# A change to a kernel

A Trainium2 kernel in raw Bass. Each change is traced through the code before it is run; then its result is given, and at the end why.

## The inputs

From the reference program:

~~~python
kernel_name = 'mk_prb_d2_jaxref_r4_c51c51'
~~~

The reference program's inputs, by name, type and shape:

~~~text
L0_attn_x: float32 [4, 2048, 256]
L0_attn_causal_mask: bool [1, 1, 512, 512]
L0_attn_W_qkv: float32 [256, 768]
L0_attn_W_out: float32 [256, 256]
L0_ffn_weight: float32 [256, 256]
L0_ffn_alpha: float32 [1]
L0_ffn_bias: float32 [256]
L1_attn_Wq: float32 [256, 256]
L1_attn_bq: float32 [256]
L1_attn_Wk: float32 [256, 64]
L1_attn_bk: float32 [64]
L1_attn_Wv: float32 [256, 64]
L1_attn_bv: float32 [64]
L1_attn_Wo: float32 [256, 256]
L1_attn_bo: float32 [256]
L1_ffn_gate_w: float32 [256, 8]
L1_ffn_Wu: float32 [8, 256, 64]
L1_ffn_Wv: float32 [8, 256, 64]
L1_ffn_Wo: float32 [8, 64, 256]
~~~

## The kernel

This version passes the check below. Parts that the changes do not touch are left out, as marked.

~~~python
from contextlib import ExitStack
import concourse.bass as bass
from concourse import mybir
F32 = mybir.dt.float32
BF16 = mybir.dt.bfloat16
U32 = mybir.dt.uint32
ALU = mybir.AluOpType
ACT = mybir.ActivationFunctionType
AX_X = mybir.AxisListType.X
P = 128
B, S, D = 4, 2048, 256
H, HD = 16, 16
KV = 4
G = H // KV
E, R = 8, 64
ER = E * R
C = D // P
TILES = S // P
W = 2
PAIRS = TILES // W
QB = 512
QT = S // QB
RB = QB // P
KC = S // P
UNITS = QT * KV * G
SUBS = KC * G
PARTS = 6
ROWS = PARTS * HD
MROW = ROWS
HB = 32
QKV1 = D + 2 * KV * HD
EPS_LN = 1e-5
EPS_DEN = 1e-6
LOADS = 17
CONSTS = 9
def two_layers(nc, x, W_qkv, W_out, W_tern, alpha, bias0, Wq, bq, Wk, bk, Wv, bv, Wo, bo, gate_w, Wu, Wve, Woe, out):
    ctx = ExitStack()
    with ctx:
        def sb(name, shape, dt=F32):
            return ctx.enter_context(nc.sbuf_tensor(name, shape, dt))
        def sem(name):
            return ctx.enter_context(nc.semaphore(name))
        bank = [ctx.enter_context(nc.psum_tensor(f"bank{i}", [P, 512], F32)) for i in range(8)]
        wqkv = sb("wqkv", [P, C, 3 * D])
        wout0 = sb("wout0", [P, C, D])
        tern_t = sb("tern_t", [P, C, D])
        w1 = sb("w1", [P, C, QKV1 + E])
        wu = sb("wu", [P, C, ER])
        wve = sb("wve", [P, C, ER])
        wout1 = sb("wout1", [P, C, D])
        woe = sb("woe", [P, ER // P, D])
        bias0_row = sb("bias0_row", [P, D])
        bo_row = sb("bo_row", [P, D])
        bias1_row = sb("bias1_row", [P, QKV1 + E])
        minus_half = sb("minus_half", [P, 1])
        minus_one = sb("minus_one", [P, RB])
        eps_ln = sb("eps_ln", [P, 1])
        carry = sb("carry", [P, 2 * W])
        carry_v = sb("carry_v", [P, 1])
        spare = sb("spare", [P, 13])
        eps_rows = sb("eps_rows", [P, 1])
        alpha_col = sb("alpha_col", [P, 1])
        ones = sb("ones", [P, P])
        tsum = sb("tsum", [P, 1])
        delta = sb("delta", [P, 2])
        ident = sb("ident", [P, P])
# ... lines 67 to 70 left out
        expert_no = sb("expert_no", [P, E])
# ... lines 72 to 75 left out
        def per_tile(name, shape, dt=F32):
            return [sb(f"{name}{j}", shape, dt) for j in range(W)]
        xin = per_tile("xin", [P, D])
        x1 = per_tile("x1", [P, D])
        st6 = per_tile("st6", [P, 6])
        mv = per_tile("mv", [P, 2])
        rstd = per_tile("rstd", [P, 1])
        xn = per_tile("xn", [P, D])
        xnT = per_tile("xnT", [P, C, P])
        phiqT = per_tile("phiqT", [P, C, P])
        phik = per_tile("phik", [P, C, P])
# ... lines 87 to 91 left out
        xn2T = per_tile("xn2T", [P, C, P])
        qkv = per_tile("qkv", [P, QKV1 + E])
        top8 = per_tile("top8", [P, 8])
        top8i = per_tile("top8i", [P, 8], U32)
        top8f = per_tile("top8f", [P, 8])
        gt = per_tile("gt", [P, 8])
        rden = per_tile("rden", [P, H])
        g1 = per_tile("g1", [P, E])
        g2 = per_tile("g2", [P, E])
        phikT = [xn[j][:].rearrange("p (c q) -> p c q", c=C) for j in range(W)]
# ... lines 102 to 108 left out
        NQK = D + KV * HD
# ... lines 110 to 131 left out
        s_x_in = [sem(f"s_x_in{j}") for j in range(W)]
        s_st_out = [sem(f"s_st_out{j}") for j in range(W)]
        def bk_(j, i):
            return bank[4 * j + i][:]
        S_BANK, MX_BANK, O_BANK, MISC_BANK = (0, 1), (2, 3, 4, 5), 6, 7
        AV_AFTER, MAXIMA_AFTER = 1, ((0,), (), (), (1, 2, 3))
        OUT_AT, TURN_AT, PROJ_AT, SHIFT_AT = 1, (3, 4), (7, 8, 9, 11), (2, 6, 10, 14)
        PROBS_RING, S_RING, MX_RING, UNIT_RING = 2, 2, 4, 2
        LEAD = G + 1
        BU = KV * G
        def unit_at(rel, qt):
            return (rel // G) % KV, rel % G, qt + rel // BU
        def tile_numbers(eng, b, p):
            return [eng.snap(b * TILES + p * W + (j + 1)) for j in range(W)]
# ... lines 146 to 186 left out
        def _(pool):
# ... lines 188 to 222 left out
            pool.wait_ge(s["w_all"], 16 * LOADS)
            with pool.Fori(0, B) as b:
                g.memset(state[0][:], 0.0).then_inc(s["state"], 1)
                with pool.Fori(0, PAIRS) as p:
                    n = tile_numbers(pool, b, p)
                    tile0 = pool.snap(p * W)
                    for j in range(W):
                        pool.wait_ge(s["mv"], n[j])
                        g.tensor_tensor(rstd[j][:], mv[j][:, 1:2], eps_ln[:], ALU.add).then_inc(s["veps"], 1)
                    for j in range(W):
                        pool.wait_ge(s["veps"], n[j])
                        g.tensor_tensor(rstd[j][:], rstd[j][:], minus_half[:], ALU.pow).then_inc(s["rstd"], 1)
                    for j in range(W):
                        pool.wait_ge(s["xn"], n[j])
                        g.tensor_tensor(x1[j][:], xin[j][:], bias0_row[:], ALU.add).then_inc(s["xb"], 1)
                    for half in range(C):
                        for j in range(W):
                            if half == 0:
                                pool.wait_ge(s["phiq"], n[j])
                            else:
                                pool.wait_ge(s["at_ps"], (n[0] - 1) * 4 + (2 * j + 2))
                            g.tensor_tensor(phiqx3[j], phiqT[j][:, half, :].unsqueeze(1).broadcast_to([P, 8, P]),
                                            head_rows[:].unsqueeze(2).broadcast_to([P, 8, P]), ALU.mult
# ... lines 246 to 250 left out
                    pool.wait_ge(s["ot_ps"], n[0])
                    g.tensor_tensor(state[0][:], state[1][:], osb[1][:], ALU.add).then_inc(s["state"], 1)
                    for j in range(W):
                        pool.wait_ge(s["mv2"], n[j])
                        g.tensor_tensor(rstd[j][:], mv[j][:, 1:2], eps_ln[:], ALU.add).then_inc(s["veps2"], 1)
                    for j in range(W):
                        pool.wait_ge(s["veps2"], n[j])
                        g.tensor_tensor(rstd[j][:], rstd[j][:], minus_half[:], ALU.pow).then_inc(s["rstd2"], 1)
                    for j in range(W):
                        pool.wait_ge(s["xn2"], n[j])
                        g.tensor_tensor(x1[j][:], x1[j][:], bo_row[:], ALU.add).then_inc(s["x1b"], 1)
                    for j in range(W):
# ... lines 263 to 279 left out
                        pool.wait_ge(s["gw"], n[j])
                        sv = su[j].rearrange("p (e r) -> p e r", e=E)
                        g.tensor_tensor(sv, sv, g1[j][:].unsqueeze(2).broadcast_to([P, E, R]), ALU.mult).then_inc(s["sg"], 1)
                def shift(unit, i):
                    u1 = pool.snap(unit + 1)
                    pool.wait_ge(s["mmax"], u1)
                    pool.wait_ge(s["mT_ps"], u1)
                    g.tensor_tensor(mtok[i][:, :, 0:1], mmax[i][:].unsqueeze(2), minus_one[:].unsqueeze(2), ALU.mult).then_inc(s["m1"], 1)
                    pool.wait_ge(s["m1"], u1)
                    g.tensor_tensor(mrest[:].unsqueeze(2), mmax[i][:].unsqueeze(2), mtok[i][:, :, 0:1], ALU.add
                                    ).then_inc(s["mrest"], 1)
                    pool.wait_ge(s["mrest"], u1)
                    g.tensor_tensor(mtok[i][:, :, 1:2], mrest[:].unsqueeze(2), minus_one[:].unsqueeze(2), ALU.mult).then_inc(s["m2"], 1)
                def block_pool(qt, last):
                    base = (b * QT + qt) * BU
                    for rel in range(LEAD, LEAD + BU):
                        if not (last and rel >= BU):
                            shift(base + rel, rel % 2)
# ... lines 298 to 303 left out
        def _(act):
# ... lines 305 to 307 left out
            act.wait_ge(s["const"], CONSTS)
            act.wait_ge(s["eps_rows"], 1)
            with act.Fori(0, B) as b:
                with act.Fori(0, PAIRS) as p:
                    n = tile_numbers(act, b, p)
                    for j in range(W):
                        act.wait_ge(s["xnT_ps"], n[j])
                        a.activation(xnT[j][:], bk_(j, 0)[:, 0:D].rearrange("p (c q) -> p c q", c=C), ACT.Copy
                                     ).then_inc(s["xnT"], 1)
                    for j in range(W):
                        act.wait_ge(s["q_ps"], n[j])
                        a.activation(phiqT[j][:], bk_(j, 1)[:, 0:D].rearrange("p (c q) -> p c q", c=C), ACT.Relu, scale=-1.0
                                     ).then_inc(s["negq"], 1)
# ... lines 321 to 326 left out
                        a.activation(phik[j][:], phik[j][:], ACT.Exp, scale=-1.0).then_inc(s["expk"], 1)
                        a.activation(vaug[j][:, :, 0:HD], bk_(j, 2)[:, D:2 * D].rearrange("p (h d) -> p h d", d=HD), ACT.Copy
                                     ).then_inc(s["vaug"], 1)
                    for j in range(W):
                        act.wait_ge(s["phikT_ps"], n[j])
                        a.activation(phikT[j], bk_(j, 0)[:, 0:D].rearrange("p (c q) -> p c q", c=C), ACT.Copy
                                     ).then_inc(s["phikT"], 1)
                    for j in range(W):
                        act.wait_ge(s["ot_ps"], n[j])
# ... lines 336 to 342 left out
                        act.wait_ge(s["xn2T_ps"], n[j])
                        a.activation(xn2T[j][:], bk_(j, 1)[:, 0:D].rearrange("p (c q) -> p c q", c=C), ACT.Copy
                                     ).then_inc(s["xn2T"], 1)
                    for j in range(W):
                        act.wait_ge(s["u_ps"], n[j])
                        a.activation(eu[j], bk_(j, 3), ACT.Tanh, scale=0.5).then_inc(s["tu"], 1)
                    for j in range(W):
# ... lines 350 to 356 left out
                    for j in range(W):
                        act.wait_ge(s["dv"], n[j])
                        a.activation(gt[j][:, 1:2], gt[j][:, 0:1], ACT.Exp).then_inc(s["edv"], 1)
                    for j in range(W):
                        act.wait_ge(s["sT_ps"], n[j])
                        a.activation(sT[j], bk_(j, 3).rearrange("p (c q) -> p c q", q=P), ACT.Copy).then_inc(s["sT"], 1)
                def shift_rows(unit, g, h, qt):
                    act.wait_ge(s["mT_ps"], unit + (1 + UNIT_RING))
                    a.activation(qaug[MROW:P, G * g + h, bass.ds(qt * QB, QB)],
                                 bank[MISC_BANK][MROW:P, 0:QB // 2].bitcast(BF16), ACT.Copy).then_inc(s["mT"], 1)
                def turn(blk, half):
                    act.wait_ge(s["turn_ps"], blk * 2 + (half + 1))
                    a.activation(on1T[:, 2 * half:2 * half + 2, :, :],
                                 bank[MISC_BANK][:].rearrange("p (r c q) -> p r c q", r=2, c=C), ACT.Copy).then_inc(s["turn"], 1)
# ... lines 371 to 402 left out
        def _(dve):
# ... lines 404 to 426 left out
            dve.wait_ge(s["const"], CONSTS)
            v.reduce_sum(eps_rows[:], eps_pick[:], AX_X).then_inc(s["eps_rows"], 1)
            v.memset(spare[:, 0:1], 0.0).then_inc(s["xb"], W)
            v.memset(spare[:, 1:2], 0.0).then_inc(s["probs"], S_RING)
            v.memset(spare[:, 2:3], 0.0).then_inc(s["av"], PROBS_RING)
            v.memset(spare[:, 3:4], 0.0).then_inc(s["mx"], MX_RING)
            v.memset(spare[:, 4:5], 0.0).then_inc(s["m2"], UNIT_RING)
# ... lines 434 to 438 left out
            for j in range(W):
                v.memset(spare[:, 6 + j:7 + j], 0.0).then_inc(s_st_out[j], 16)
            dve.wait_ge(s["w_all"], 16 * LOADS)
            def norm(j, n, src, k):
                sfx = "" if k == 1 else "2"
                return sfx
            with dve.Fori(0, B) as b:
                with dve.Fori(0, PAIRS) as p:
                    n = tile_numbers(dve, b, p)
                    pair = dve.snap(b * PAIRS + p + 1)
                    tok = [dve.snap(p * (W * P) + j * P) for j in range(W)]
                    def layer_norm(src, st, m, r, done, ready):
                        for j in range(W):
                            ready(j)
                            v.bn_stats(st6[j][:], src[j][:]).then_inc(s[st], 1)
                        dve.wait_ge(s[st], n[W - 1])
                        v.memset(carry_v[:], 0.0)
                        for j in range(W):
                            v.bn_aggr(mv[j][:], st6[j][:]).then_inc(s[m], 1)
                        for j in range(W):
                            dve.wait_ge(s[r], n[j])
                            v.tensor_scalar(xn[j][:], src[j][:], mv[j][:, 0:1], rstd[j][:], ALU.subtract, ALU.mult
                                            ).then_inc(s[done], 1)
                    for j in range(W):
                        dve.wait_ge(s_st_out[j], (b * (TILES // W) + 1) * 16)
                    layer_norm(xin, "st", "mv", "rstd", "xn", lambda j: dve.wait_ge(s_x_in[j], pair * 16))
                    for j in range(W):
                        dve.wait_ge(s["expq"], n[j])
                        v.scalar_tensor_tensor(out=phiqT[j][:].rearrange("p c q -> p (c q)"), in0=bk_(j, 1)[:, 0:D], scalar=1.0,
# ... lines 468 to 471 left out
                        v.scalar_tensor_tensor(out=phik[j][:].rearrange("p c q -> p (c q)"), in0=bk_(j, 2)[:, 0:D], scalar=1.0,
                                               in1=phik[j][:].rearrange("p c q -> p (c q)"), op0=ALU.add, op1=ALU.max
                                               ).then_inc(s["phik"], 1)
                    for j in range(W):
                        dve.wait_ge(s["u0_ps"], n[j])
                        v.tensor_tensor(osb[j][:].rearrange("p (c h e) -> p c h e", c=C, h=8),
                                        bk_(j, 3).rearrange("p (c h e) -> p c h e", c=C, h=8),
# ... lines 479 to 488 left out
                        dve.wait_ge(s["den_ps"], n[j])
                        o = bk_(j, 2).rearrange("p (h e) -> p h e", e=HB)
                        v.reciprocal(rden[j][:].unsqueeze(2), o[:, :, HD:HD + 1]).then_inc(s["rden"], 1)
                    for j in range(W):
                        dve.wait_ge(s["rden"], n[j])
                        v.tensor_tensor(on0[j], bk_(j, 2).rearrange("p (h e) -> p h e", e=HB)[:, :, 0:HD],
                                        rden[j][:].unsqueeze(2).broadcast_to([P, H, HD]), ALU.mult).then_inc(s["on"], 1)
                    for j in range(W):
                        dve.wait_ge(s["y0_ps"], n[j])
                        dve.wait_ge(s["xb"], n[j] + W)
                        v.tensor_tensor(x1[j][:], x1[j][:], bk_(j, 0)[:, 0:D], ALU.add).then_inc(s["x1"], 1)
                    layer_norm(x1, "st2", "mv2", "rstd2", "xn2", lambda j: dve.wait_ge(s["x1"], n[j]))
                    for j in range(W):
                        dve.wait_ge(s["prj_ps"], n[j])
                        v.tensor_tensor(qkv[j][:], bk_(j, 2)[:, 0:QKV1 + E], bias1_row[:], ALU.add).then_inc(s["qkv"], 1)
# ... lines 504 to 524 left out
                        v.tensor_copy(top8f[j][:], top8i[j][:]).then_inc(s["topf"], 1)
# ... lines 526 to 530 left out
                        dve.wait_ge(s["edv"], n[j])
                        v.tensor_scalar(gt[j][:, 2:3], gt[j][:, 1:2], 1.0, 2.0, ALU.add, ALU.mult).then_inc(s["gsum"], 1)
                    for j in range(W):
                        dve.wait_ge(s["ve_ps"], n[j])
                        dve.wait_ge(s["su"], n[j])
                        v.tensor_tensor(su[j], su[j], bk_(j, 0), ALU.mult).then_inc(s["sv"], 1)
                    for j in range(W):
                        dve.wait_ge(s["gsum"], n[j])
                        v.reciprocal(gt[j][:, 3:4], gt[j][:, 2:3]).then_inc(s["w1st"], 1)
                    for j in range(W):
                        dve.wait_ge(s["w1st"], n[j])
                        v.tensor_tensor(gt[j][:, 4:5], gt[j][:, 3:4], gt[j][:, 1:2], ALU.mult).then_inc(s["w2nd"], 1)
# ... lines 543 to 551 left out
                        dve.wait_ge(s["g1"], n[j])
                        dve.wait_ge(s["g2"], n[j])
                        v.tensor_tensor(g1[j][:], g1[j][:], g2[j][:], ALU.add).then_inc(s["gw"], 1)
                    for j in range(W):
                        dve.wait_ge(s["qa_ps"], n[j])
                        v.tensor_copy(qaug[0:ROWS, 0:8, bass.ds(tok[j], P)],
                                      bk_(j, 1).bitcast(BF16).rearrange("p (h q) -> p h q", h=8)[0:ROWS]).then_inc(s["qa"], 1)
# ... lines 559 to 568 left out
                        dve.wait_ge(s["x1b"], n[j])
                        v.tensor_tensor(xres[:, bass.ds(p * W + j, 1), :], x1[j][:].unsqueeze(1),
                                        bk_(j, 0)[:, 0:D].unsqueeze(1), ALU.add).then_inc(s["xres"], 1)
                def maxima(first, i, k):
                    dve.wait_ge(s["mx_ps"], first + (k + 1))
                    v.reduce_max(mx[i][:, k // 4, k % 4:k % 4 + 1], bank[MX_BANK[k % MX_RING]][:], AX_X).then_inc(s["mx"], 1)
                def unit_maximum(unit, first, i):
                    dve.wait_ge(s["mx"], first + (16 + MX_RING))
                    dve.wait_ge(s["m2"], unit + 1)
                    v.reduce_max(mmax[i][:], mx[i][:], AX_X).then_inc(s["mmax"], 1)
                def normalize(grp, g):
                    o = bank[MISC_BANK][:].rearrange("p (r h e) -> p r h e", r=RB, h=G)
                    dve.wait_ge(s["out_ps"], grp + 1)
                    v.reciprocal(rden1[:].unsqueeze(3), o[:, :, :, HD:HD + 1]).then_inc(s["rden1"], 1)
                    dve.wait_ge(s["rden1"], grp + 1)
                    v.tensor_tensor(on1.rearrange("p r (h g d) -> p r h g d", h=G, g=KV)[:, :, :, g, :], o[:, :, :, 0:HD],
                                    rden1[:].unsqueeze(3).broadcast_to([P, RB, G, HD]), ALU.mult).then_inc(s["on1"], 1)
                def projected(qt, r):
                    dve.wait_ge(s["y_ps"], b * TILES + qt * RB + (r + 1))
                    dve.wait_ge(s_st_out[r % W], (b * (TILES // W) + qt * (RB // W) + (r // W + 1)) * 16)
                    v.tensor_tensor(ytile[r % W][:].unsqueeze(1), xres[:, bass.ds(qt * RB + r, 1), :],
                                    bank[MISC_BANK][:, 0:D].unsqueeze(1), ALU.add).then_inc(s["y"], 1)
# ... lines 591 to 620 left out
        def _(pe):
# ... lines 622 to 633 left out
            pe.wait_ge(s["tern"], 1)
            pe.wait_ge(s["k_rows"], 2)
            with pe.Fori(0, B) as b:
                with pe.Fori(0, PAIRS) as p:
                    n = tile_numbers(pe, b, p)
                    for j in range(W):
                        pe.wait_ge(s["xn"], n[j])
                        for c in range(C):
                            last = t.transpose(bk_(j, 0)[:, c * P:(c + 1) * P], xn[j][:, c * P:(c + 1) * P], ident[:])
                        last.then_inc(s["xnT_ps"], 1)
                    for j in range(W):
                        pe.wait_ge(s["xnT"], n[j])
                        for m in range(C):
                            for c in range(C):
                                last = mm(bk_(j, 1)[:, m * P:(m + 1) * P], wqkv[:, c, m * P:(m + 1) * P], xnT[j][:, c, :],
                                          start=c == 0, stop=c == C - 1)
                        last.then_inc(s["q_ps"], 1)
                        for c in range(C):
                            last = mm(bk_(j, 2), xnT[j][:, c, :], wqkv[:, c, D:3 * D], start=c == 0, stop=c == C - 1)
                        last.then_inc(s["kv_ps"], 1)
                    for j in range(W):
                        pe.wait_ge(s["phik"], n[j])
                        for c in range(C):
                            last = t.transpose(bk_(j, 0)[:, c * P:(c + 1) * P], phik[j][:, c, :], ident[:])
                        last.then_inc(s["phikT_ps"], 1)
                        pe.wait_ge(s["vaug"], n[j])
                        for c in range(C):
# ... lines 661 to 663 left out
                    for half in range(C):
                        for j in range(W):
                            pe.wait_ge(s["phikT"], n[j])
                            pe.wait_ge(s["phiqx"], (n[j] - (j + 1)) * 2 + (half * W + j + 1))
                            for q in (2 * half, 2 * half + 1):
                                if q == 3:
                                    pe.wait_ge(s["um"], n[j])
                                mm(bk_(j, (1, 2, 0, 3)[q]), phikT[j][:, half, :],
                                   phiqx[j][:, (q % 2) * 512:(q % 2 + 1) * 512], start=True, stop=True).then_inc(s["at_ps"], 1)
# ... lines 673 to 685 left out
                        for g in range(KV):
                            last = t.transpose(bk_(j, 2)[:, g * P:(g + 1) * P], osb[j][:, g * P:(g + 1) * P], ident[:])
                        last.then_inc(s["den_ps"], 1)
                    for j in range(W):
                        pe.wait_ge(s["on"], n[j])
                        for c in range(C):
                            last = t.transpose(bk_(j, 1)[:, c * P:(c + 1) * P], am[j][:, c * P:(c + 1) * P], ident[:])
                        last.then_inc(s["onT_ps"], 1)
                    for j in range(W):
                        for c in range(C):
                            mm(bk_(j, 0)[:, 0:D], xnT[j][:, c, :], tern_t[:, c, :], start=c == 0, stop=False)
                        pe.wait_ge(s["onT"], n[j])
                        for c in range(C):
                            last = mm(bk_(j, 0)[:, 0:D], on0T[j][:, c, :], wout0[:, c, :], start=False, stop=c == C - 1)
# ... lines 700 to 707 left out
                        for c in range(C):
                            last = mm(bk_(j, 2)[:, 0:QKV1 + E], xn2T[j][:, c, :], w1[:, c, :], start=c == 0, stop=c == C - 1)
                        last.then_inc(s["prj_ps"], 1)
                    for j in range(W):
                        for w, dst, sm in ((wu, 3, "u_ps"), (wve, 0, "ve_ps")):
                            for c in range(C):
                                last = mm(bk_(j, dst), xn2T[j][:, c, :], w[:, c, :], start=c == 0, stop=c == C - 1)
                            last.then_inc(s[sm], 1)
                    def to_rows(j, bank_, tok, heads):
                        dst = bk_(j, bank_).bitcast(BF16)
                        for i, h in enumerate(heads):
                            last = t.transpose(dst[0:ROWS, i * P:(i + 1) * P], tok[j][:, h, 0:PARTS, :].rearrange("p s d -> p (s d)"),
                                               ident_b[:])
                        return last
                    for j in range(W):
                        pe.wait_ge(s["qtok_a"], n[j])
                        pe.wait_ge(s["qtok_p"], n[j] * 2)
                        to_rows(j, 1, qtok, range(0, 8)).then_inc(s["qa_ps"], 1)
                        pe.wait_ge(s["part0"], n[j])
                        to_rows(j, 2, qtok, range(8, 16)).then_inc(s["qb_ps"], 1)
                    for j in range(W):
# ... lines 729 to 738 left out
                        for c in range(ER // P):
                            last = mm(bk_(j, 0)[:, 0:D], sT[j][:, c, :], woe[:, c, :], start=c == 0, stop=c == ER // P - 1)
                        last.then_inc(s["y1_ps"], 1)
                def maxima(first, gg, h, qt, k):
                    pe.wait_ge(s["mx"], first + (k + 1))
                    mm(bank[MX_BANK[k % MX_RING]][:], qaug[0:ROWS, G * gg + h, bass.ds(qt * QB + (k // 4) * P, P)],
                       kaug[0:ROWS, gg, (k % 4) * 512:(k % 4 + 1) * 512], start=True, stop=True).then_inc(s["mx_ps"], 1)
                def shift_rows(unit, i):
                    pe.wait_ge(s["m2"], unit + (1 + UNIT_RING))
                    pe.wait_ge(s["mT"], unit + 1)
                    for r in range(RB):
                        last = t.transpose(bank[MISC_BANK][MROW:P, r * (P // 2):(r + 1) * (P // 2)].bitcast(BF16), mtok[i][:, r, :],
                                           ident_b[:])
                    last.then_inc(s["mT_ps"], 1)
                def to_queries(grp):
                    pe.wait_ge(s["osb1"], grp + 2)
                    pe.wait_ge(s["on1"], grp + 1)
                    for r in range(RB):
                        last = t.transpose(bank[MISC_BANK][:, r * P:(r + 1) * P], osb1[:, r * P:(r + 1) * P], ident[:])
                    last.then_inc(s["out_ps"], 1)
                def turn(blk, half, units):
                    pe.wait_ge(s["on1"], (blk + 1) * KV + 1)
                    if half == 0:
                        pe.wait_ge(s["mT"], units + 1)
                    else:
                        pe.wait_ge(s["turn"], blk * 2 + 1)
                    for r in range(2):
                        for c in range(C):
                            last = t.transpose(bank[MISC_BANK][:, (C * r + c) * P:(C * r + c + 1) * P],
                                               on1[:, 2 * half + r, c * P:(c + 1) * P], ident[:])
                    last.then_inc(s["turn_ps"], 1)
                def project(blk, r, units):
                    pe.wait_ge(s["turn"], blk * 2 + 2)
                    pe.wait_ge(s["y"], blk * RB + (r + 1))
                    pe.wait_ge(s["mT"], units + 1)
                    for c in range(C):
                        last = mm(bank[MISC_BANK][:, 0:D], on1T[:, r, c, :], wout1[:, c, :], start=c == 0, stop=c == C - 1)
                    last.then_inc(s["y_ps"], 1)
# ... lines 777 to 780 left out
                    def weighted(first, g, kc):
                        pe.wait_ge(s["probs"], first + (G * (kc + 1) + S_RING))
                        for h in range(G):
                            last = mm(bank[O_BANK][HB * h:HB * (h + 1), :], v1[:, kc, g, :], probs[(G * kc + h) % (2 * G)],
                                      start=kc == 0, stop=kc == KC - 1, skip_group_check=True)
                        last.then_inc(s["av"], 1)
# ... lines 787 to 842 left out
_INS = ["L0_attn_x", "L0_attn_W_qkv", "L0_attn_W_out", "L0_ffn_weight", "L0_ffn_alpha", "L0_ffn_bias",
        "L1_attn_Wq", "L1_attn_bq", "L1_attn_Wk", "L1_attn_bk", "L1_attn_Wv", "L1_attn_bv", "L1_attn_Wo", "L1_attn_bo",
        "L1_ffn_gate_w", "L1_ffn_Wu", "L1_ffn_Wv", "L1_ffn_Wo"]
def kernel(**inputs):
# ... lines 847 to 852 left out
    for name in _INS:
        a = _np.ascontiguousarray(inputs[name])
        arrays[f"in_{name}_dram"] = a
        args.append(nc.dram_tensor(f"in_{name}_dram", a.shape, _mybir.dt.from_np(a.dtype), kind="ExternalInput").ap())
    args.append(nc.dram_tensor("out_0_dram", (B, S, D), _mybir.dt.float32, kind="ExternalOutput").ap())
# ... lines 858 to 861 left out
~~~

## The check

Each version is built for the chip and then run in the instruction-level simulator with its race detector on. The run must end, and the outputs must be finite and agree with the reference within bounds. A version can fail by a data race, a semaphore race, a deadlock, NaN or inf, wrong values, a read of memory that it has not written, or a refusal by the build. The simulator fills memory that was never written with NaN and refuses most reads of bytes that still belong to an earlier tile. The race detector takes semaphore waits and drains, with what follows from them, as order. Queue order serves between TensorE's matmuls and transposes, except in the row-tile case below; on another engine it does not order a compute instruction's write after an earlier compute instruction's read, whatever the distance. It also counts as data races, when nothing orders them, two engines on one PSUM bank and 32-partition quadrant, reads included; two matmuls from different row tiles of one tiling mode into one bank and quadrant; and two Pool instructions in which different Q7 cores both read or both write the same 16 partitions, the cores being counted from each operand's start partition. A wait on an engine's compute instruction covers its earlier compute instructions. Most reads of SBUF or PSUM bytes last written under another tensor's name are refused, padding included.

## Change 1, to the kernel above

~~~diff
--- before.py
+++ after.py
@@ -57,7 +57,7 @@
         eps_ln = sb("eps_ln", [P, 1])
         carry = sb("carry", [P, 2 * W])
         carry_v = sb("carry_v", [P, 1])
-        spare = sb("spare", [P, 13])
+        spare = sb("spare", [P, 14])
         eps_rows = sb("eps_rows", [P, 1])
         alpha_col = sb("alpha_col", [P, 1])
         ones = sb("ones", [P, P])
@@ -223,22 +223,21 @@
             pool.wait_ge(s["w_all"], 16 * LOADS)
             with pool.Fori(0, B) as b:
                 g.memset(state[0][:], 0.0).then_inc(s["state"], 1)
-                with pool.Fori(0, PAIRS) as p:
+                def front_pool(n):
+                    for j in range(W):
+                        pool.wait_ge(s["mv"], n[j])
+                        g.tensor_tensor(rstd[j][:], mv[j][:, 1:2], eps_ln[:], ALU.add).then_inc(s["veps"], 1)
+                    for j in range(W):
+                        pool.wait_ge(s["veps"], n[j])
+                        g.tensor_tensor(rstd[j][:], rstd[j][:], minus_half[:], ALU.pow).then_inc(s["rstd"], 1)
+                def rest_pool(p, more):
                     n = tile_numbers(pool, b, p)
                     tile0 = pool.snap(p * W)
-                    for j in range(W):
-                        pool.wait_ge(s["mv"], n[j])
-                        g.tensor_tensor(rstd[j][:], mv[j][:, 1:2], eps_ln[:], ALU.add).then_inc(s["veps"], 1)
-                    for j in range(W):
-                        pool.wait_ge(s["veps"], n[j])
-                        g.tensor_tensor(rstd[j][:], rstd[j][:], minus_half[:], ALU.pow).then_inc(s["rstd"], 1)
-                    for j in range(W):
-                        pool.wait_ge(s["xn"], n[j])
-                        g.tensor_tensor(x1[j][:], xin[j][:], bias0_row[:], ALU.add).then_inc(s["xb"], 1)
                     for half in range(C):
                         for j in range(W):
                             if half == 0:
                                 pool.wait_ge(s["phiq"], n[j])
+                                pool.wait_ge(s["kt"], n[j])
                             else:
                                 pool.wait_ge(s["at_ps"], (n[0] - 1) * 4 + (2 * j + 2))
                             g.tensor_tensor(phiqx3[j], phiqT[j][:, half, :].unsqueeze(1).broadcast_to([P, 8, P]),
@@ -251,11 +250,14 @@
                     pool.wait_ge(s["ot_ps"], n[0])
                     g.tensor_tensor(state[0][:], state[1][:], osb[1][:], ALU.add).then_inc(s["state"], 1)
                     for j in range(W):
+                        g.tensor_tensor(x1[j][:], xin[j][:], bias0_row[:], ALU.add).then_inc(s["xb"], 1)
+                    for j in range(W):
                         pool.wait_ge(s["mv2"], n[j])
                         g.tensor_tensor(rstd[j][:], mv[j][:, 1:2], eps_ln[:], ALU.add).then_inc(s["veps2"], 1)
-                    for j in range(W):
                         pool.wait_ge(s["veps2"], n[j])
                         g.tensor_tensor(rstd[j][:], rstd[j][:], minus_half[:], ALU.pow).then_inc(s["rstd2"], 1)
+                    if more:
+                        front_pool(tile_numbers(pool, b, p + 1))
                     for j in range(W):
                         pool.wait_ge(s["xn2"], n[j])
                         g.tensor_tensor(x1[j][:], x1[j][:], bo_row[:], ALU.add).then_inc(s["x1b"], 1)
@@ -280,6 +282,10 @@
                         pool.wait_ge(s["gw"], n[j])
                         sv = su[j].rearrange("p (e r) -> p e r", e=E)
                         g.tensor_tensor(sv, sv, g1[j][:].unsqueeze(2).broadcast_to([P, E, R]), ALU.mult).then_inc(s["sg"], 1)
+                front_pool(tile_numbers(pool, b, 0))
+                with pool.Fori(0, PAIRS - 1) as p:
+                    rest_pool(p, True)
+                rest_pool(PAIRS - 1, False)
                 def shift(unit, i):
                     u1 = pool.snap(unit + 1)
                     pool.wait_ge(s["mmax"], u1)
@@ -308,12 +314,12 @@
             act.wait_ge(s["const"], CONSTS)
             act.wait_ge(s["eps_rows"], 1)
             with act.Fori(0, B) as b:
-                with act.Fori(0, PAIRS) as p:
-                    n = tile_numbers(act, b, p)
+                def copy_x(n):
                     for j in range(W):
                         act.wait_ge(s["xnT_ps"], n[j])
                         a.activation(xnT[j][:], bk_(j, 0)[:, 0:D].rearrange("p (c q) -> p c q", c=C), ACT.Copy
                                      ).then_inc(s["xnT"], 1)
+                def phi(n):
                     for j in range(W):
                         act.wait_ge(s["q_ps"], n[j])
                         a.activation(phiqT[j][:], bk_(j, 1)[:, 0:D].rearrange("p (c q) -> p c q", c=C), ACT.Relu, scale=-1.0
@@ -327,6 +333,8 @@
                         a.activation(phik[j][:], phik[j][:], ACT.Exp, scale=-1.0).then_inc(s["expk"], 1)
                         a.activation(vaug[j][:, :, 0:HD], bk_(j, 2)[:, D:2 * D].rearrange("p (h d) -> p h d", d=HD), ACT.Copy
                                      ).then_inc(s["vaug"], 1)
+                def rest_act(p, more):
+                    n = tile_numbers(act, b, p)
                     for j in range(W):
                         act.wait_ge(s["phikT_ps"], n[j])
                         a.activation(phikT[j], bk_(j, 0)[:, 0:D].rearrange("p (c q) -> p c q", c=C), ACT.Copy
@@ -343,6 +351,9 @@
                         act.wait_ge(s["xn2T_ps"], n[j])
                         a.activation(xn2T[j][:], bk_(j, 1)[:, 0:D].rearrange("p (c q) -> p c q", c=C), ACT.Copy
                                      ).then_inc(s["xn2T"], 1)
+                    if more:
+                        following = tile_numbers(act, b, p + 1)
+                        copy_x(following)
                     for j in range(W):
                         act.wait_ge(s["u_ps"], n[j])
                         a.activation(eu[j], bk_(j, 3), ACT.Tanh, scale=0.5).then_inc(s["tu"], 1)
@@ -357,9 +368,17 @@
                     for j in range(W):
                         act.wait_ge(s["dv"], n[j])
                         a.activation(gt[j][:, 1:2], gt[j][:, 0:1], ACT.Exp).then_inc(s["edv"], 1)
+                    if more:
+                        phi(following)
                     for j in range(W):
                         act.wait_ge(s["sT_ps"], n[j])
                         a.activation(sT[j], bk_(j, 3).rearrange("p (c q) -> p c q", q=P), ACT.Copy).then_inc(s["sT"], 1)
+                n0 = tile_numbers(act, b, 0)
+                copy_x(n0)
+                phi(n0)
+                with act.Fori(0, PAIRS - 1) as p:
+                    rest_act(p, True)
+                rest_act(PAIRS - 1, False)
                 def shift_rows(unit, g, h, qt):
                     act.wait_ge(s["mT_ps"], unit + (1 + UNIT_RING))
                     a.activation(qaug[MROW:P, G * g + h, bass.ds(qt * QB, QB)],
@@ -427,6 +446,8 @@
             dve.wait_ge(s["const"], CONSTS)
             v.reduce_sum(eps_rows[:], eps_pick[:], AX_X).then_inc(s["eps_rows"], 1)
             v.memset(spare[:, 0:1], 0.0).then_inc(s["xb"], W)
+            v.memset(spare[:, 12:13], 0.0).then_inc(s["kt"], W)
+            v.memset(spare[:, 13:14], 0.0).then_inc(s["qb"], W)
             v.memset(spare[:, 1:2], 0.0).then_inc(s["probs"], S_RING)
             v.memset(spare[:, 2:3], 0.0).then_inc(s["av"], PROBS_RING)
             v.memset(spare[:, 3:4], 0.0).then_inc(s["mx"], MX_RING)
@@ -439,29 +460,18 @@
             for j in range(W):
                 v.memset(spare[:, 6 + j:7 + j], 0.0).then_inc(s_st_out[j], 16)
             dve.wait_ge(s["w_all"], 16 * LOADS)
-            def norm(j, n, src, k):
-                sfx = "" if k == 1 else "2"
-                return sfx
             with dve.Fori(0, B) as b:
-                with dve.Fori(0, PAIRS) as p:
-                    n = tile_numbers(dve, b, p)
-                    pair = dve.snap(b * PAIRS + p + 1)
-                    tok = [dve.snap(p * (W * P) + j * P) for j in range(W)]
-                    def layer_norm(src, st, m, r, done, ready):
-                        for j in range(W):
-                            ready(j)
-                            v.bn_stats(st6[j][:], src[j][:]).then_inc(s[st], 1)
-                        dve.wait_ge(s[st], n[W - 1])
-                        v.memset(carry_v[:], 0.0)
-                        for j in range(W):
-                            v.bn_aggr(mv[j][:], st6[j][:]).then_inc(s[m], 1)
-                        for j in range(W):
-                            dve.wait_ge(s[r], n[j])
-                            v.tensor_scalar(xn[j][:], src[j][:], mv[j][:, 0:1], rstd[j][:], ALU.subtract, ALU.mult
-                                            ).then_inc(s[done], 1)
-                    for j in range(W):
-                        dve.wait_ge(s_st_out[j], (b * (TILES // W) + 1) * 16)
-                    layer_norm(xin, "st", "mv", "rstd", "xn", lambda j: dve.wait_ge(s_x_in[j], pair * 16))
+                def statistics_x(j, n):
+                    dve.wait_ge(s_x_in[j], (n[0] + (W - 1)) * (16 // W))
+                    v.bn_stats(st6[j][:], xin[j][:]).then_inc(s["st"], 1)
+                    dve.wait_ge(s["st"], n[j])
+                    v.memset(carry_v[:], 0.0)
+                    v.bn_aggr(mv[j][:], st6[j][:]).then_inc(s["mv"], 1)
+                def normalized(src, ready, done, j, n):
+                    dve.wait_ge(s[ready], n[j])
+                    v.tensor_scalar(xn[j][:], src[j][:], mv[j][:, 0:1], rstd[j][:], ALU.subtract, ALU.mult
+                                    ).then_inc(s[done], 1)
+                def phi(n):
                     for j in range(W):
                         dve.wait_ge(s["expq"], n[j])
                         v.scalar_tensor_tensor(out=phiqT[j][:].rearrange("p c q -> p (c q)"), in0=bk_(j, 1)[:, 0:D], scalar=1.0,
@@ -472,6 +482,9 @@
                         v.scalar_tensor_tensor(out=phik[j][:].rearrange("p c q -> p (c q)"), in0=bk_(j, 2)[:, 0:D], scalar=1.0,
                                                in1=phik[j][:].rearrange("p c q -> p (c q)"), op0=ALU.add, op1=ALU.max
                                                ).then_inc(s["phik"], 1)
+                def rest_dve(p, more):
+                    n = tile_numbers(dve, b, p)
+                    tok = [dve.snap(p * (W * P) + j * P) for j in range(W)]
                     for j in range(W):
                         dve.wait_ge(s["u0_ps"], n[j])
                         v.tensor_tensor(osb[j][:].rearrange("p (c h e) -> p c h e", c=C, h=8),
@@ -489,7 +502,6 @@
                         dve.wait_ge(s["den_ps"], n[j])
                         o = bk_(j, 2).rearrange("p (h e) -> p h e", e=HB)
                         v.reciprocal(rden[j][:].unsqueeze(2), o[:, :, HD:HD + 1]).then_inc(s["rden"], 1)
-                    for j in range(W):
                         dve.wait_ge(s["rden"], n[j])
                         v.tensor_tensor(on0[j], bk_(j, 2).rearrange("p (h e) -> p h e", e=HB)[:, :, 0:HD],
                                         rden[j][:].unsqueeze(2).broadcast_to([P, H, HD]), ALU.mult).then_inc(s["on"], 1)
@@ -497,7 +509,19 @@
                         dve.wait_ge(s["y0_ps"], n[j])
                         dve.wait_ge(s["xb"], n[j] + W)
                         v.tensor_tensor(x1[j][:], x1[j][:], bk_(j, 0)[:, 0:D], ALU.add).then_inc(s["x1"], 1)
-                    layer_norm(x1, "st2", "mv2", "rstd2", "xn2", lambda j: dve.wait_ge(s["x1"], n[j]))
+                        dve.wait_ge(s["x1"], n[j])
+                        v.bn_stats(st6[j][:], x1[j][:]).then_inc(s["st2"], 1)
+                        dve.wait_ge(s["st2"], n[j])
+                        v.memset(carry_v[:], 0.0)
+                        v.bn_aggr(mv[j][:], st6[j][:]).then_inc(s["mv2"], 1)
+                        normalized(x1, "rstd2", "xn2", j, n)
+                    if more:
+                        following = tile_numbers(dve, b, p + 1)
+                        for j in range(W):
+                            statistics_x(j, following)
+                        for j in range(W):
+                            dve.wait_ge(s["xn2T_ps"], n[j])
+                            normalized(xin, "rstd", "xn", j, following)
                     for j in range(W):
                         dve.wait_ge(s["prj_ps"], n[j])
                         v.tensor_tensor(qkv[j][:], bk_(j, 2)[:, 0:QKV1 + E], bias1_row[:], ALU.add).then_inc(s["qkv"], 1)
@@ -531,27 +555,29 @@
                         dve.wait_ge(s["edv"], n[j])
                         v.tensor_scalar(gt[j][:, 2:3], gt[j][:, 1:2], 1.0, 2.0, ALU.add, ALU.mult).then_inc(s["gsum"], 1)
                     for j in range(W):
+                        dve.wait_ge(s["gsum"], n[j])
+                        v.reciprocal(gt[j][:, 3:4], gt[j][:, 2:3]).then_inc(s["w1st"], 1)
+                    for j in range(W):
+                        dve.wait_ge(s["w1st"], n[j])
+                        v.tensor_tensor(gt[j][:, 4:5], gt[j][:, 3:4], gt[j][:, 1:2], ALU.mult).then_inc(s["w2nd"], 1)
+                    for j in range(W):
+                        dve.wait_ge(s["topf"], n[j])
+                        v.tensor_scalar(g1[j][:], expert_no[:], top8f[j][:, 0:1], gt[j][:, 3:4], ALU.is_equal, ALU.mult
+                                        ).then_inc(s["g1"], 1)
+                    for j in range(W):
+                        dve.wait_ge(s["w2nd"], n[j])
+                        v.tensor_scalar(g2[j][:], expert_no[:], top8f[j][:, 1:2], gt[j][:, 4:5], ALU.is_equal, ALU.mult
+                                        ).then_inc(s["g2"], 1)
+                    for j in range(W):
+                        dve.wait_ge(s["g1"], n[j])
+                        dve.wait_ge(s["g2"], n[j])
+                        v.tensor_tensor(g1[j][:], g1[j][:], g2[j][:], ALU.add).then_inc(s["gw"], 1)
+                    if more:
+                        phi(following)
+                    for j in range(W):
                         dve.wait_ge(s["ve_ps"], n[j])
                         dve.wait_ge(s["su"], n[j])
                         v.tensor_tensor(su[j], su[j], bk_(j, 0), ALU.mult).then_inc(s["sv"], 1)
-                    for j in range(W):
-                        dve.wait_ge(s["gsum"], n[j])
-                        v.reciprocal(gt[j][:, 3:4], gt[j][:, 2:3]).then_inc(s["w1st"], 1)
-                    for j in range(W):
-                        dve.wait_ge(s["w1st"], n[j])
-                        v.tensor_tensor(gt[j][:, 4:5], gt[j][:, 3:4], gt[j][:, 1:2], ALU.mult).then_inc(s["w2nd"], 1)
-                    for j in range(W):
-                        dve.wait_ge(s["topf"], n[j])
-                        v.tensor_scalar(g1[j][:], expert_no[:], top8f[j][:, 0:1], gt[j][:, 3:4], ALU.is_equal, ALU.mult
-                                        ).then_inc(s["g1"], 1)
-                    for j in range(W):
-                        dve.wait_ge(s["w2nd"], n[j])
-                        v.tensor_scalar(g2[j][:], expert_no[:], top8f[j][:, 1:2], gt[j][:, 4:5], ALU.is_equal, ALU.mult
-                                        ).then_inc(s["g2"], 1)
-                    for j in range(W):
-                        dve.wait_ge(s["g1"], n[j])
-                        dve.wait_ge(s["g2"], n[j])
-                        v.tensor_tensor(g1[j][:], g1[j][:], g2[j][:], ALU.add).then_inc(s["gw"], 1)
                     for j in range(W):
                         dve.wait_ge(s["qa_ps"], n[j])
                         v.tensor_copy(qaug[0:ROWS, 0:8, bass.ds(tok[j], P)],
@@ -569,6 +595,16 @@
                         dve.wait_ge(s["x1b"], n[j])
                         v.tensor_tensor(xres[:, bass.ds(p * W + j, 1), :], x1[j][:].unsqueeze(1),
                                         bk_(j, 0)[:, 0:D].unsqueeze(1), ALU.add).then_inc(s["xres"], 1)
+                n0 = tile_numbers(dve, b, 0)
+                for j in range(W):
+                    dve.wait_ge(s_st_out[j], (b * (TILES // W) + 1) * 16)
+                    statistics_x(j, n0)
+                for j in range(W):
+                    normalized(xin, "rstd", "xn", j, n0)
+                phi(n0)
+                with dve.Fori(0, PAIRS - 1) as p:
+                    rest_dve(p, True)
+                rest_dve(PAIRS - 1, False)
                 def maxima(first, i, k):
                     dve.wait_ge(s["mx_ps"], first + (k + 1))
                     v.reduce_max(mx[i][:, k // 4, k % 4:k % 4 + 1], bank[MX_BANK[k % MX_RING]][:], AX_X).then_inc(s["mx"], 1)
@@ -634,13 +670,13 @@
             pe.wait_ge(s["tern"], 1)
             pe.wait_ge(s["k_rows"], 2)
             with pe.Fori(0, B) as b:
-                with pe.Fori(0, PAIRS) as p:
-                    n = tile_numbers(pe, b, p)
+                def turn_x(n):
                     for j in range(W):
                         pe.wait_ge(s["xn"], n[j])
                         for c in range(C):
-                            last = t.transpose(bk_(j, 0)[:, c * P:(c + 1) * P], xn[j][:, c * P:(c + 1) * P], ident[:])
+                            last = t.transpose(bk_(j, 1)[:, c * P:(c + 1) * P], xn[j][:, c * P:(c + 1) * P], ident[:])
                         last.then_inc(s["xnT_ps"], 1)
+                def project_x(n, before):
                     for j in range(W):
                         pe.wait_ge(s["xnT"], n[j])
                         for m in range(C):
@@ -648,13 +684,18 @@
                                 last = mm(bk_(j, 1)[:, m * P:(m + 1) * P], wqkv[:, c, m * P:(m + 1) * P], xnT[j][:, c, :],
                                           start=c == 0, stop=c == C - 1)
                         last.then_inc(s["q_ps"], 1)
+                        if before is not None:
+                            pe.wait_ge(s["qkv"], before[j])
                         for c in range(C):
                             last = mm(bk_(j, 2), xnT[j][:, c, :], wqkv[:, c, D:3 * D], start=c == 0, stop=c == C - 1)
                         last.then_inc(s["kv_ps"], 1)
+                def rest_pe(p, more):
+                    n = tile_numbers(pe, b, p)
                     for j in range(W):
                         pe.wait_ge(s["phik"], n[j])
-                        for c in range(C):
-                            last = t.transpose(bk_(j, 0)[:, c * P:(c + 1) * P], phik[j][:, c, :], ident[:])
+                        pe.wait_ge(s["kt"], n[j])
+                        for c in range(C):
+                            last = t.transpose(bk_(j, 1)[:, c * P:(c + 1) * P], phik[j][:, c, :], ident[:])
                         last.then_inc(s["phikT_ps"], 1)
                         pe.wait_ge(s["vaug"], n[j])
                         for c in range(C):
@@ -666,7 +707,9 @@
                             pe.wait_ge(s["phikT"], n[j])
                             pe.wait_ge(s["phiqx"], (n[j] - (j + 1)) * 2 + (half * W + j + 1))
                             for q in (2 * half, 2 * half + 1):
-                                if q == 3:
+                                if q == 1:
+                                    pe.wait_ge(s["qb"], n[j])
+                                if q == 2:
                                     pe.wait_ge(s["um"], n[j])
                                 mm(bk_(j, (1, 2, 0, 3)[q]), phikT[j][:, half, :],
                                    phiqx[j][:, (q % 2) * 512:(q % 2 + 1) * 512], start=True, stop=True).then_inc(s["at_ps"], 1)
@@ -686,14 +729,14 @@
                         for g in range(KV):
                             last = t.transpose(bk_(j, 2)[:, g * P:(g + 1) * P], osb[j][:, g * P:(g + 1) * P], ident[:])
                         last.then_inc(s["den_ps"], 1)
+                        for c in range(C):
+                            mm(bk_(j, 0)[:, 0:D], xnT[j][:, c, :], tern_t[:, c, :], start=c == 0, stop=False)
                     for j in range(W):
                         pe.wait_ge(s["on"], n[j])
                         for c in range(C):
                             last = t.transpose(bk_(j, 1)[:, c * P:(c + 1) * P], am[j][:, c * P:(c + 1) * P], ident[:])
                         last.then_inc(s["onT_ps"], 1)
                     for j in range(W):
-                        for c in range(C):
-                            mm(bk_(j, 0)[:, 0:D], xnT[j][:, c, :], tern_t[:, c, :], start=c == 0, stop=False)
                         pe.wait_ge(s["onT"], n[j])
                         for c in range(C):
                             last = mm(bk_(j, 0)[:, 0:D], on0T[j][:, c, :], wout0[:, c, :], start=False, stop=c == C - 1)
@@ -708,11 +751,19 @@
                         for c in range(C):
                             last = mm(bk_(j, 2)[:, 0:QKV1 + E], xn2T[j][:, c, :], w1[:, c, :], start=c == 0, stop=c == C - 1)
                         last.then_inc(s["prj_ps"], 1)
-                    for j in range(W):
-                        for w, dst, sm in ((wu, 3, "u_ps"), (wve, 0, "ve_ps")):
-                            for c in range(C):
-                                last = mm(bk_(j, dst), xn2T[j][:, c, :], w[:, c, :], start=c == 0, stop=c == C - 1)
-                            last.then_inc(s[sm], 1)
+                    if more:
+                        following = tile_numbers(pe, b, p + 1)
+                        turn_x(following)
+                    for j in range(W):
+                        for c in range(C):
+                            last = mm(bk_(j, 3), xn2T[j][:, c, :], wu[:, c, :], start=c == 0, stop=c == C - 1)
+                        last.then_inc(s["u_ps"], 1)
+                    if more:
+                        project_x(following, n)
+                    for j in range(W):
+                        for c in range(C):
+                            last = mm(bk_(j, 0), xn2T[j][:, c, :], wve[:, c, :], start=c == 0, stop=c == C - 1)
+                        last.then_inc(s["ve_ps"], 1)
                     def to_rows(j, bank_, tok, heads):
                         dst = bk_(j, bank_).bitcast(BF16)
                         for i, h in enumerate(heads):
@@ -722,6 +773,9 @@
                     for j in range(W):
                         pe.wait_ge(s["qtok_a"], n[j])
                         pe.wait_ge(s["qtok_p"], n[j] * 2)
+                        if more:
+                            pe.wait_ge(s["phiq"], following[j])
+                            pe.wait_ge(s["phik"], following[j])
                         to_rows(j, 1, qtok, range(0, 8)).then_inc(s["qa_ps"], 1)
                         pe.wait_ge(s["part0"], n[j])
                         to_rows(j, 2, qtok, range(8, 16)).then_inc(s["qb_ps"], 1)
@@ -739,6 +793,12 @@
                         for c in range(ER // P):
                             last = mm(bk_(j, 0)[:, 0:D], sT[j][:, c, :], woe[:, c, :], start=c == 0, stop=c == ER // P - 1)
                         last.then_inc(s["y1_ps"], 1)
+                n0 = tile_numbers(pe, b, 0)
+                turn_x(n0)
+                project_x(n0, None)
+                with pe.Fori(0, PAIRS - 1) as p:
+                    rest_pe(p, True)
+                rest_pe(PAIRS - 1, False)
                 def maxima(first, gg, h, qt, k):
                     pe.wait_ge(s["mx"], first + (k + 1))
                     mm(bank[MX_BANK[k % MX_RING]][:], qaug[0:ROWS, G * gg + h, bass.ds(qt * QB + (k // 4) * P, P)],
~~~

### Trace

1. Hunks, in order.
- `spare` grows from 13 to 14 columns.
- Pool: `front_pool` (`veps`, `rstd`) is split off. `rest_pool` gains a `kt` wait before `phiqx3`. The `xb` add moves behind `ot_ps`, `veps2`/`rstd2` are merged per j, and the next pair's front runs before `x1b`.
- ACT: `copy_x`, `phi` and `rest_act`; the next pair's `copy_x` follows `xn2T`, and its `phi` follows `edv`.
- DVE: presets of W on `kt` and `qb` (columns 12, 13). `statistics_x`, `normalized`, `phi` and `rest_dve`; the gate arithmetic moves ahead of `sv`.
- PE: `turn_x` and the `phik` transposes change their destination from bank index 0 to index 1. `project_x` waits for `qkv`. New waits on `kt`, `qb`, `phiq`, `phik`; the `um` wait moves from q 3 to q 2; the tern matmuls move earlier; `u` and `ve` are split.

2. Counts in `statistics_x`. `(n[0] + (W-1)) * (16 // W)`: at b=0, p=0, n[0]=1, giving 2*8=16. At p=3, n[0]=7, giving 64=4*16. At b=3, p=7, n[0]=63, giving 512=32*16. These equal the old `pair * 16`.

3. Can the early front overwrite `mv`, `st6` or `rstd` while layer norm 2 still uses them? DVE waits for `rstd2` of both j inside `normalized(x1, ...)` before `statistics_x(j, following)`. The Pool reads of `mv` and the DVE reads of `st6` precede `rstd2`. DVE's own read of `mv` in `normalized` is covered by `dve.wait_ge(s["st"], n[j])` before `bn_aggr`, as a wait covers earlier instructions of that engine. Pool rewrites `rstd` after `mv` of the following tile, which DVE issues behind both reads. The `st` wait also separates the `carry_v` memsets. This closes.

4. `xn[j]` is shared with `phikT[j]`. The next pair's `normalized(xin, ...)` writes it after `dve.wait_ge(s["xn2T_ps"], n[j])`, so the PE transposes of the second norm have finished. ACT later writes `phikT` there after `phikT_ps`, which follows `turn_x` on PE. This closes.

5. `x1` lost its `xn` wait on Pool. The previous reader is DVE's `xres` of the pair before. Pool now waits for `ot_ps`. PE reaches that only beyond `pe.wait_ge(s["um"], n[j])`, and the printed DVE order puts the `u0_ps` consumer after the previous `xres`. The line that increments `um` is left out, but bank index 3 and the wait's old place fit that consumer. No fault appears.

6. The bank change, first trip. PE now runs `last = t.transpose(bk_(j, 1)[:, c * P:(c + 1) * P], xn[j]...)` and then increments `xnT_ps`. For j=0 the transposed data lie in `bank[1]` and for j=1 in `bank[5]`, columns 0 to 255. The consumer in `copy_x` is `a.activation(xnT[j][:], bk_(j, 0)[:, 0:D]...)`, a context line that the diff leaves as it was. Is there a second copy from index 1? The hunk defines `copy_x` with this activation alone, and `xnT` has no other printed writer.

So at b=0, p=0, after `xnT_ps` reaches 1, ACT reads `bank[0]` columns 0 to 255; after 2 it reads `bank[4]`. The mismatch holds on every schedule, because the wait is met by writes to other banks.

7. Who wrote banks 0 and 4 before this read? In the printed pair code, index 0 is first written by the q 2 matmul, then by the tern matmuls, the `on0T` matmuls, `ve` and `y1`. All of these sit in `rest_pe`, after `project_x(n0, None)`, which itself waits for `xnT`. The block phase, which also uses these banks, comes after all pairs. The PE preamble, lines 622 to 633, is left out and may use a bank for a small total. Nothing printed shows 256 columns of both bank 0 and bank 4 being filled. In the passing code the transposes themselves filled them. Without a preamble write, the very first `copy_x` reads PSUM that was never written, which holds NaN.

8. `phikT` has the same fault. PE transposes `phik` into `bk_(j, 1)`, while ACT keeps `a.activation(phikT[j], bk_(j, 0)[:, 0:D]...)`. In pair 0 this is again an unwritten index 0. From pair 1 on it reads the `y1` left there, while DVE's `xres` may read the same bank: `phikT_ps` requires `phik` and `kt`, neither of which shows `xres` done. The Trainium skill's PSUM page counts two engines on one bank and quadrant as a collision, reads included. That is a possible bank conflict, but later than step 6.

9. Remaining banks. `turn_x` into index 1 comes after `prj`, whose wait for the `xn2T` copy lies among left-out lines. `kv` into index 2 is held by `pe.wait_ge(s["qkv"], before[j])`. `to_rows` into indices 1 and 2 waits for `phiq` and `phik` of the following tile. q 1 into index 2 waits for `qb`, and q 2 into index 0 waits for `um`. The tern group stays open in index 0 while transposes go to indices 2 and 1, so its zero region, one bank by the Trainium skill's PSUM page, is not disturbed.

10. Presets. With W added, `kt >= n[j]` means that the same j of the previous pair is done. Other waits on `kt` and `qb`, the use of `spare` column 12, and whether Pool's `sg` waits for `sv` now that `gw` precedes it, are left out. They cannot be settled.

11. Is there a cycle? DVE's next statistics need `xin`. DVE's next `xn` needs `xn2T_ps` and the Pool front, and Pool reaches the front after `rstd2`. PE's `project_x` needs `xnT` and `qkv`, both issued before anything that waits on it. ACT's `phi` needs `q_ps` and `kv_ps`. DVE's `phi` precedes `sv`, and PE's `ve` does not wait for it. No cycle shows.

12. Weighing. The certain fault is that ACT reads index 0 while PE writes index 1, met in the first pair. The first effect is a read of unwritten PSUM in banks 0 and 4. If the hidden preamble had filled both, the values would be wrong instead. The bank conflict of step 8 comes in the second pair. Forecast: refusal on a read of memory never written, with NaN as the nearest alternative name for it.

Verdict before the run: it reads memory that it has not written, or goes out of bounds (chance of passing: 3 in 100).

### Result

The version read memory that it had not written, or went out of bounds.

~~~text
RuntimeError: Attempt to read data for psum tensor bank4 (id: 5) accessed memory that's uninitialized
~~~

## Why change 1 failed

Another version passed the same check. Against the failing version:

~~~diff
--- before.py
+++ after.py
@@ -317,7 +317,7 @@
                 def copy_x(n):
                     for j in range(W):
                         act.wait_ge(s["xnT_ps"], n[j])
-                        a.activation(xnT[j][:], bk_(j, 0)[:, 0:D].rearrange("p (c q) -> p c q", c=C), ACT.Copy
+                        a.activation(xnT[j][:], bk_(j, 1)[:, 0:D].rearrange("p (c q) -> p c q", c=C), ACT.Copy
                                      ).then_inc(s["xnT"], 1)
                 def phi(n):
                     for j in range(W):
@@ -337,7 +337,7 @@
                     n = tile_numbers(act, b, p)
                     for j in range(W):
                         act.wait_ge(s["phikT_ps"], n[j])
-                        a.activation(phikT[j], bk_(j, 0)[:, 0:D].rearrange("p (c q) -> p c q", c=C), ACT.Copy
+                        a.activation(phikT[j], bk_(j, 1)[:, 0:D].rearrange("p (c q) -> p c q", c=C), ACT.Copy
                                      ).then_inc(s["phikT"], 1)
                     for j in range(W):
                         act.wait_ge(s["ot_ps"], n[j])
~~~

The rule comes from the message: a read of PSUM bytes never written is refused. Change 1 made `turn_x` transpose into `bk_(j, 1)[:, c * P:(c + 1) * P]`, so `xnT_ps` now announces data in `bank[1]` and `bank[5]`. `copy_x` still reads `bk_(j, 0)[:, 0:D]`, which is `bank[0]` for j=0 and `bank[4]` for j=1. The wait is met, but the consumer opens the other bank.

ACT issues j=0 first, yet the message names `bank4`. So the j=0 read was let through, likely because left-out lines before the loop had filled those columns of `bank[0]`. The j=1 read then stopped. The message names no instruction; the first `copy_x` is the likely reader, since every printed write to `bank[4]` sits in `rest_pe` or in the later `maxima` of the block phase, which PE reaches after waiting for `xnT`.

In the kernel before the change, both transposes wrote `bk_(j, 0)`, the bank that ACT read.

The first hunk of the repair moves the `copy_x` read to index 1. The second does the same for `phikT`, whose producer had moved too. Both cure the fault, since reader and writer name one bank again.

A chip would be harmed: it would copy whatever index 0 holds. The Trainium skill's PSUM page says nothing resets that data between executes (not run).

The trace in hindsight. Step 6 decided it: the producer moved to index 1 while the context line in `copy_x` stayed at index 0. Step 7 left the preamble open, and rightly.

Step 12 is too wide: "a read of unwritten PSUM in banks 0 and 4". The message names only `bank4`, and the j=0 read comes earlier on ACT without a refusal, so `bank[0]` was likely written there by unseen lines. Step 8's "an unwritten index 0" in pair 0 is likely too wide in the same way, for j=0.

Step 8's second fault, ACT and DVE on index 0, was never reached (not run). The passing version does not have it: `phikT` is read from index 1.

Steps 5, 9 and 10 rested partly on left-out lines. The pass of the repaired version settles those doubts for the simulator.

To carry over. When a change moves a PSUM producer to another bank, look up every consumer behind its semaphore and check that the bank index moved with it, unchanged context lines included.
